# A change to a kernel

A Trainium2 kernel in raw Bass. Each change is traced through the code before it is run; then its result is given, and at the end why.

## The inputs

From the reference program:

~~~python
kernel_name = 'mk_cond_resid_d2_seqx_r4_a6ac93'
_drawn_inputs = setup_inputs
def setup_inputs(seed: int=0):
    np.random.seed(seed)
    _w = jnp.asarray
    def _rec_inputs():
        import jax
        import jax.numpy as jnp
        _rk = jax.random.key(seed)
        x = -0.000125 + 0.9999 * jax.random.normal(jax.random.fold_in(_rk, 1), (2, 1024, 256), jnp.float32)
        _lenS = 1024 - jax.random.randint(jax.random.fold_in(_rk, 7), (2,), 0, max(1, 1024 // 4) + 1, jnp.int32)
        _lenS2 = 1024 - jax.random.randint(jax.random.fold_in(_rk, 8), (2,), 0, max(1, 1024 // 4) + 1, jnp.int32)
        cond_1024 = 0.00513981 + 1.0024 * jax.random.normal(jax.random.fold_in(_rk, 11), (2, 256), jnp.float32)
        return (x, cond_1024)
    x, cond_1024 = _rec_inputs()
    def _L0_cond_setup():
        import jax, jax.numpy as jnp
        import numpy as np
        IN_FEATURES = 256
        OUT_FEATURES = 256
        BATCH = 32
        SEQ = 256
        EPS = 1e-08
        key = jax.random.key(seed)
        k1, k2, k3 = jax.random.split(key, 3)
        Efou = jax.random.normal(k1, (BATCH, SEQ, IN_FEATURES), dtype=jnp.float32)
        y = jax.random.normal(k2, (BATCH, IN_FEATURES), dtype=jnp.float32)
        weight = jax.random.normal(k3, (IN_FEATURES, OUT_FEATURES), dtype=jnp.float32)
        return {'Efou': Efou, 'y': y, 'weight': weight}
    _L0_cond_all = _L0_cond_setup()
    _L0_cond_in = {k: v for k, v in _L0_cond_all.items() if k in ('weight',)}
    del _L0_cond_all
    def _L1_cond_setup():
        import jax, jax.numpy as jnp
        import numpy as np
        import math
        N, T, D, H = (64, 128, 256, 256)
        key = jax.random.key(seed)
        k1, k2, k3, k4 = jax.random.split(key, 4)
        x = jax.random.normal(k1, (N, T, D), dtype=jnp.float32)
        h0 = jax.random.normal(k2, (N, H), dtype=jnp.float32)
        Wx = jax.random.normal(k3, (D, 4 * H), dtype=jnp.float32) / math.sqrt(D)
        Wh = jax.random.normal(k4, (H, 4 * H), dtype=jnp.float32) / math.sqrt(H)
        b = jnp.zeros((4 * H,), dtype=jnp.float32)
        return {'x': x, 'h0': h0, 'Wx': Wx, 'Wh': Wh, 'b': b}
    _L1_cond_all = _L1_cond_setup()
    _L1_cond_in = {k: v for k, v in _L1_cond_all.items() if k in ('Wx', 'Wh', 'b')}
    del _L1_cond_all
    return {'x': x, 'cond_1024': cond_1024, 'L0_cond_weight': _L0_cond_in['weight'], 'L1_cond_Wx': _L1_cond_in['Wx'], 'L1_cond_Wh': _L1_cond_in['Wh'], 'L1_cond_b': _L1_cond_in['b']}
def setup_inputs(seed=0):
    import zlib
    import numpy as np
    out = dict(_drawn_inputs(seed))
    spreads = {'L1_cond_b': (0.0, 0.355)}
    factors = {}
    for name, (base, spread) in spreads.items():
        noise = np.random.default_rng([zlib.crc32(name.encode()), seed]).standard_normal(out[name].shape)
        drawn = base * np.exp(spread * noise) if base else spread * noise
        out[name] = jnp.asarray(drawn.astype(out[name].dtype))
    for name, factor in factors.items():
        out[name] = (out[name] * factor).astype(out[name].dtype)
    return out
~~~

## The kernel

This version passes the check below. Lines that stand in the diff are not repeated here, as marked.

~~~python
from contextlib import ExitStack
import concourse.bass as bass
from concourse import mybir
F32 = mybir.dt.float32
F16 = mybir.dt.float16
BF16 = mybir.dt.bfloat16
U32 = mybir.dt.uint32
ALU = mybir.AluOpType
ACT = mybir.ActivationFunctionType
AX = mybir.AxisListType
P = 128
BANK = 512
UNROLL = 8
# ... lines 14 to 24 stand in the diff
    K = D // P
    M = wx.shape[1] // P
    G = M // K
# ... lines 28 to 33 stand in the diff
    with ExitStack() as ctx:
        def sb(name, shape, dt=F32):
            return ctx.enter_context(nc.sbuf_tensor(name, shape, dt))
        def sem(name):
            return ctx.enter_context(nc.semaphore(name))
        x_rows = sb("x_rows", [P, B * NT, D])
        w_sb = sb("w_sb", [P, K, D])
        wx_sb = sb("wx_sb", [P, K, G * D])
        wh_sb = sb("wh_sb", [P, K, G * D])
        small_rows = sb("small_rows", [NSMALL, P])
        ident = sb("ident", [P, P])
        ident_b = sb("ident_b", [P, P], BF16)
        ones_row = sb("ones_row", [1, P])
        small = sb("small", [P, NSMALL])
        ys = sb("ys", [P, B, K])
        ys2 = sb("ys2", [P, B, K])
        w2 = sb("w2", [P, K, D])
        wy = sb("wy", [P, B, K, D])
        var = sb("var", [P, CB])
        root = sb("root", [P, CB])
# ... lines 54 to 68 stand in the diff
        rest = sb("rest", [P, M * B, HALF])
        hring = sb("hring", [P, UNROLL, CB])
        sig_f = sb("sig_f", [P, CB])
        scan_in = sb("scan_in", [P, 6 * CB + 2 + 2])
        scan_a = scan_in[:, 0:3 * CB].rearrange("p (c s) -> p c s", s=3)
        scan_b = scan_in[:, 3 * CB + 2:6 * CB + 2].rearrange("p (c s) -> p c s", s=3)
        sig_ig = scan_in[:, 2:6 * CB + 2].rearrange("p (h c s) -> p h c s", h=2, s=3)[:, :, :, 0]
        scan_h = sb("scan_h", [P, CB, 3])
        h_parts = sb("h_parts", [P, 2, CB, 3], F16)
        y_cols = sb("y_cols", [P, B, UNROLL, K])
        y_rows = sb("y_rows", [P, QUAD])
        psum = ctx.enter_context(nc.psum_tensor("psum", [P, 8, BANK], F32))
        banks = [psum[:, i, :] for i in range(8)]
        sums = slice(2 * CB, 3 * CB)
        pre_f = banks[F_BANK][:, sums]
        pre_o = banks[O_BANK][:, 2 * CB:2 * CB + B]
        pre_g = banks[G_BANK][:, sums]
        pre_ig = psum[:, I_BANK:G_BANK + 1, sums]
        cell = banks[CELL][:, 0:3 * CB].rearrange("p (c s) -> p c s", s=3)
        s_x = [[sem(f"s_x{b}_{n}") for n in range(NB)] for b in range(B)]
        s_w, s_wx, s_wh, s_small = sem("s_w"), sem("s_wx"), sem("s_wh"), sem("s_small")
        s_zero, s_ident, s_identb, s_ones = sem("s_zero"), sem("s_ident"), sem("s_identb"), sem("s_ones")
        s_filled = sem("s_filled")
        s_act, s_dve = sem("s_act"), sem("s_dve")
        s_ys2, s_w2, s_wy = sem("s_ys2"), sem("s_w2"), sem("s_wy")
        s_wh2, s_wx2 = sem("s_wh2"), sem("s_wx2")
        s_wmax, s_scales = sem("s_wmax"), sem("s_scales")
# ... lines 96 to 101 stand in the diff
        hring_saved, pool_seen, store_seen = sem("hring_saved"), sem("pool_seen"), sem("store_seen")
        h_hi, h_lo, h_all = sem("h_hi"), sem("h_lo"), sem("h_all")
        f_mm, g_mm = sem("f_mm"), sem("g_mm")
        o0_mm, o_mm = sem("o0_mm"), sem("o_mm")
        f_sum, o0_sum = sem("f_sum"), sem("o0_sum")
        ig_in = sem("ig_in")
        f_act, o0_act, o_act = sem("f_act"), sem("o0_act"), sem("o_act")
        cell_in, c_done, t_done = sem("cell_in"), sem("c_done"), sem("t_done")
# ... lines 110 to 122 stand in the diff
        def read_out(g):
            who = groups[g][1]
            return (s_act if who == "act" else s_dve), sum(1 for _, e in groups[:g + 1] if e == who)
        def last_read(kind, n=None):
            found = {}
            for g, (what, who) in enumerate(groups):
                if what[0] == kind and (n is None or what[3] == n):
                    found[who] = read_out(g)
            return list(found.values())
        block = ctx.enter_context(nc.Block())
        @block.sync
# ... lines 134 to 145 stand in the diff
            sp.sem_inc(s_out, 2 * 16 * stores)
            with sp.Fori(0, NI) as i:
                sp.wait_ge(y_turned, i + 2)
                sp.sem_inc(store_seen, 1)
                for q in range(stores):
                    sp.dma_start(out_t[q, :, bass.ds(i * (UNROLL * K), UNROLL * K), :],
                                 y_rows[q * QUAD:(q + 1) * QUAD, :]).then_inc(s_out, 16)
            sp.wait_ge(s_out, 16 * stores * (NI + 2))
        @block.gpsimd
        def _(pool):
            nc.gpsimd.memset(ident[:, :], 0.0).then_inc(s_zero, 1)
            nc.gpsimd.memset(ones_row[:, :], 1.0).then_inc(s_ones, 1)
            pool.wait_ge(s_zero, 1)
            nc.gpsimd.affine_select(out=ident[:, :], in_=ident[:, :], compare_op=ALU.not_equal, fill=1.0,
# ... lines 160 to 166 stand in the diff
                return ap.rearrange("p (g c) s -> p g c s", g=G)
# ... lines 168 to 175 stand in the diff
                nc.gpsimd.tensor_tensor(res, src, parts(half, 0), ALU.subtract).then_inc(s_pool, 1)
                settle()
                nc.gpsimd.tensor_copy(parts(half, 1), res).then_inc(s_pool, 1)
                settle()
                nc.gpsimd.tensor_tensor(parts(half, 2), res, parts(half, 1), ALU.subtract).then_inc(ring_full, 1)
            def save(half, t0):
                columns = y_cols[:, :, half * HALF:(half + 1) * HALF, :].rearrange("p b s k -> p k b s")
                now = xt[:, :, :, bass.ds(t0, HALF)]
                nc.gpsimd.tensor_tensor(columns, now, hring[:, half * HALF:(half + 1) * HALF, :].rearrange("p s (k b) -> p k b s", b=B),
                                        ALU.add).then_inc(hring_saved, 1)
# ... lines 186 to 207 stand in the diff
                        pool.wait_ge(y_turned, i + 1)
                        pool.sem_inc(pool_seen, 1)
                    save(half, t + half * HALF)
            for half in range(2):
                pool.wait_ge(h_all, T - UNROLL + (half + 1) * HALF)
                if half == 0:
                    pool.wait_ge(y_turned, NI)
                save(half, T - UNROLL + half * HALF)
        @block.tensor
        def _(pe):
            def start_group(what):
                g = order[what]
                if g >= 8:
                    pe.wait_ge(*read_out(g - 8))
                return banks[g % 8]
            def mm(out_, lhs, rhs, first, last):
                return nc.tensor.matmul(out_, lhs, rhs, start=first, stop=last, skip_group_check=True)
            pe.wait_ge(s_ident, 1)
            pe.wait_ge(s_small, 32)
            nc.tensor.transpose(start_group(("small",))[:, 0:NSMALL], small_rows[:, :],
                                ident[0:NSMALL, 0:NSMALL]).then_inc(s_filled, 1)
            bank = start_group(("var",))
            pe.wait_ge(s_ys2, 1)
            pe.wait_ge(s_w2, 1)
            for m in range(K):
                for k in range(K):
                    last = mm(bank[:, m * B:(m + 1) * B], w2[:, k, m * P:(m + 1) * P], ys2[:, :, k], m == 0 and k == 0, k == K - 1)
            last.then_inc(s_filled, 1)
            def transpose_x(n):
                for b in range(B):
                    pe.wait_ge(s_x[b][n], 16)
                    for k in range(K):
                        bank = start_group(("xt", b, k, n))
                        for j in range(BANK // P):
# ... lines 242 to 256 stand in the diff
            h0 = small[:, 0:B * K].rearrange("p (b k) -> p b k", k=K)
            for m in range(M):
# ... lines 259 to 293 stand in the diff
                start = 2 * CB if bank == I_BANK else 0
                return banks[bank][:, start + B * first:start + B * last].rearrange("p (c b) -> p c b", b=B)
            def in_ring(gate, u, part, first, last):
                return ring[:, u, gate, part, B * first:B * last].rearrange("p (c b) -> p c b", b=B)
            def input_apart(gate, u, first, last):
                columns = apart(gate, first, last)
                mm(columns.rearrange("p c q b -> p q c b"), ident_b[:, :],
                   ring[:, u, gate, 0:2, B * first:B * last].rearrange("p q (c b) -> p q c b", b=B), True, True)
                return mm(columns[:, :, 0, :], ident_b[:, :], in_ring(gate, u, 2, first, last), False, True)
            def input_together(gate, bank, u, first, last):
                for part in range(3):
                    mm_ = mm(together(bank, first, last), ident_b[:, :], in_ring(gate, u, part, first, last), part == 0, True)
                return mm_
            def products(gate, bank, h_part, first, last):
                for c in range(first, last):
                    m = gate * K + c
                    for k in range(K):
                        for w_part in range(2):
                            mm_ = mm(together(bank, c, c + 1)[:, 0, :], wh_p[:, w_part, k, m * P:(m + 1) * P],
                                     h_parts[:, h_part, k * B:(k + 1) * B, 2], False, True)
                return mm_
            def products_apart(gate, first, last):
                for c in range(first, last):
                    m = gate * K + c
                    for k in range(K):
                        for w_part in range(2):
                            mm_ = mm(apart(gate, c, c + 1)[:, 0, :, :], wh_p[:, w_part, k, m * P:(m + 1) * P],
                                     h_parts[:, :, k * B:(k + 1) * B, 2], False, True)
                return mm_
            for gate_mm in (f_mm, g_mm, o0_mm, o_mm):
# ... lines 324 to 334 stand in the diff
                    input_apart(GATE_O, u, 0, 1)
# ... lines 336 to 341 stand in the diff
                    products_apart(GATE_F, 0, K).then_inc(f_mm, 1)
                    products_apart(GATE_G, 0, K).then_inc(g_mm, 1)
                    products(GATE_I, I_BANK, 1, 0, K).then_inc(ig_in, 1)
                    products_apart(GATE_O, 0, 1).then_inc(o0_mm, 1)
                    products(GATE_O, O_REST, 0, 1, K)
                    products(GATE_O, O_REST, 1, 1, K).then_inc(o_mm, 1)
        @block.vector
        def _(dve):
            chain = [0]
            def link(ins):
                chain[0] += 1
                ins.then_inc(s_chain, 1)
                dve.wait_ge(s_chain, chain[0])
            def group(what):
                dve.wait_ge(s_filled, order[what] + 1)
                return bank_of(what)
            dve.wait_ge(*read_out(order[("small",)]))
            link(nc.vector.tensor_scalar(ys[:, :, :], small[:, 0:B * K].rearrange("p (b k) -> p b k", k=K),
                                         1.0 / float(D) ** 0.5, None, ALU.mult))
# ... lines 361 to 372 stand in the diff
            bank = group(("var",))
            nc.vector.tensor_scalar(var[:, :], bank[:, 0:CB], EPS, None, ALU.add).then_inc(s_dve, 1)
            def read_x(n):
# ... lines 376 to 416 stand in the diff
            link(nc.vector.memset(scan_h[:, :, :], 0.0))
# ... lines 418 to 435 stand in the diff
            nc.vector.memset(cell, 0.0).then_inc(c_done, 1)
            def parts_of(gate, chunks):
                return banks[BANK_OF_GATE[gate]][:, 0:2 * B * chunks].rearrange("p (c q b) -> p c b q", b=B, q=2)
            def by_chunk(ap):
                return ap.rearrange("p (c b) -> p c b", b=B)
            def flat(ap):
                return ap.rearrange("p c s -> p (c s)")
            columns = y_cols[:, :, :, :].rearrange("p b s k -> p (b s k)")
            dve.sem_inc(f_sum, 1)
            dve.sem_inc(o0_sum, 1)
            with dve.Fori(0, NI) as i:
                t = i * UNROLL
                for u in range(UNROLL):
                    step = dve.snap(t + u + 2)
                    both = dve.snap((t + u + 1) * 2)
                    dve.wait_ge(f_mm, step)
                    nc.vector.tensor_reduce(by_chunk(pre_f), parts_of(GATE_F, K), AX.X, ALU.add).then_inc(f_sum, 1)
                    dve.wait_ge(g_mm, step)
                    nc.vector.tensor_reduce(by_chunk(pre_g), parts_of(GATE_G, K), AX.X, ALU.add).then_inc(ig_in, 1)
                    dve.wait_ge(f_act, step)
                    nc.vector.tensor_tensor(scan_b[:, :, 2], sig_f[:, :], cell[:, :, 2], ALU.mult).then_inc(cell_in, 1)
                    dve.wait_ge(o0_mm, step)
                    nc.vector.tensor_reduce(by_chunk(pre_o), parts_of(GATE_O, 1), AX.X, ALU.add).then_inc(o0_sum, 1)
                    dve.wait_ge(cell_in, both)
                    nc.vector.tensor_tensor_scan(flat(cell), flat(scan_a), flat(scan_b),
                                                 0.0, ALU.mult, ALU.add).then_inc(c_done, 1)
                    dve.wait_ge(t_done, step)
                    nc.vector.scalar_tensor_tensor(out=h_parts[:, 0, :, 2], in0=scan_h[:, :, 1], scalar=2.0 ** H_SCALE,
                                                   in1=scan_h[:, :, 2], op0=ALU.mult, op1=ALU.mult).then_inc(h_hi, 1)
                    dve.wait_ge(h_hi, step)
                    nc.vector.tensor_tensor_scan(flat(h_parts[:, 1, :, :]), flat(scan_h[:, :, :]), flat(h_parts[:, 0, :, :]),
                                                 0.0, ALU.mult, ALU.subtract).then_inc(h_lo, 1)
                    if u % HALF == 0:
                        dve.wait_ge(hring_saved, 2 * i + u // HALF + 1)
                    nc.vector.tensor_tensor(hring[:, u, :], scan_h[:, :, 1], scan_h[:, :, 2], ALU.mult).then_inc(h_all, 1)
                    if u == HALF:
                        dve.wait_ge(s_out, (i + 1) * (16 * (P // QUAD)))
                        nc.vector.transpose(y_rows[:, :], columns).then_inc(y_turned, 1)
            dve.wait_ge(hring_saved, 2 + 2 * NI)
            dve.wait_ge(s_out, 16 * (P // QUAD) * (NI + 1))
            nc.vector.transpose(y_rows[:, :], columns).then_inc(y_turned, 1)
        @block.scalar
        def _(act):
            act.dma_start(w_sb[:, :, :], w.rearrange("(k p) o -> p k o", p=P)).then_inc(s_w, 16)
            def group(what):
                act.wait_ge(s_filled, order[what] + 1)
                return bank_of(what)
            bank = group(("small",))
            nc.scalar.copy(small[:, :], bank[:, 0:NSMALL]).then_inc(s_act, 1)
            def read_x(n):
                for b in range(B):
                    bank = group(("xt", b, 1, n))
                    nc.scalar.copy(xt[:, 1, b, n * BANK:(n + 1) * BANK], bank[:, :]).then_inc(s_act, 1)
            def load_tables():
                nc.scalar.activation(sig_f[:, 0:1], scales[:, 0:1], ACT.Sigmoid).then_inc(s_table, 1)
                nc.scalar.activation(sig_f[:, 1:2], scales[:, 0:1], ACT.Tanh).then_inc(o_act, 1)
            act.wait_ge(*read_out(order[("var",)]))
            nc.scalar.activation(root[:, :], var[:, :], ACT.Sqrt).then_inc(s_var, 1)
# ... lines 494 to 516 stand in the diff
                    act.wait_ge(f_sum, step)
                    nc.scalar.activation(sig_f[:, :], pre_f, ACT.Sigmoid, scale=unscale).then_inc(f_act, 1)
                    act.wait_ge(ig_in, both)
                    nc.scalar.activation(sig_ig, pre_ig, ACT.Sigmoid, scale=unscale).then_inc(cell_in, 1)
                    act.wait_ge(o0_sum, step)
                    nc.scalar.activation(scan_h[:, 0:B, 1], pre_o, ACT.Sigmoid, scale=unscale).then_inc(o0_act, 1)
                    act.wait_ge(o_mm, step)
# ... lines 524 to 529 stand in the diff
    import numpy as _np
    import concourse.bacc as _bacc
    from concourse import mybir as _mybir
    from concourse.bass_utils import run_bass_kernel_spmd as _run
    nc = _bacc.Bacc("TRN2", target_bir_lowering=False, num_devices=1)
    arrays, args = {}, []
    for name in _INS:
        a = _np.ascontiguousarray(inputs[name])
        arrays[f"in_{name}_dram"] = a
        args.append(nc.dram_tensor(f"in_{name}_dram", a.shape, _mybir.dt.from_np(a.dtype), kind="ExternalInput").ap())
    for i, (shape, dtype) in enumerate(_OUTS):
        dt = _mybir.dt.from_np(_np.dtype(dtype))
        args.append(nc.dram_tensor(f"out_{i}_dram", shape, dt, kind="ExternalOutput").ap())
    cond_resid_lstm(nc, *args)
    r = _run(nc, [arrays], core_ids=[0])
    got = tuple(r.results[0][f"out_{i}_dram"] for i in range(len(_OUTS)))
    return got[0]
~~~

## The check

Each version is built for the chip and then run in the instruction-level simulator with its race detector on. The run must end, and the outputs must be finite and agree with the reference within bounds. A version can fail by a data race, a semaphore race, a deadlock, NaN or inf, wrong values, a read of memory that it has not written, or a refusal by the build. The simulator fills memory that was never written with NaN and refuses most reads of bytes that still belong to an earlier tile.

## Change 1, to the kernel above

~~~diff
--- before.py
+++ after.py
@@ -14,11 +14,13 @@
 HALF = UNROLL // 2
 EPS = 1e-8
 QUAD = 32
+LEAD = 17
+AHEAD = 2 * LEAD
 H_SCALE = 12
 W_TOP = 14
 EXPONENT = 0x7F800000
 GATE_I, GATE_F, GATE_O, GATE_G = range(4)
-I_BANK, G_BANK, F_BANK, O_BANK, O_REST, CELL, FREE, FREE_TOO = range(8)
+I_BANK, G_BANK, F_BANK, O_BANK, O_REST, CELL, X_BANK, UNUSED = range(8)
 BANK_OF_GATE = (I_BANK, F_BANK, O_BANK, G_BANK)
 def cond_resid_lstm(nc, x, cond, w, wx, wh, bias, out):
     B, T, D = x.shape
@@ -28,6 +30,8 @@
     CB = K * B
     NT = T // P
     NI = T // UNROLL
+    ITEMS = M * B
+    assert NI == (T // P) * ITEMS and LEAD == ITEMS + 1 and ITEMS & (ITEMS - 1) == 0 and NI & (NI - 1) == 0 and B == 2
     NB = T // BANK
     NSMALL = B * K + M
     assert D == K * P and G == 4 and T % BANK == 0 and T % UNROLL == 0
@@ -54,15 +58,20 @@
         d0 = sb("d0", [P, CB])
         d_tmp = sb("d_tmp", [P, 3, CB])
         d_sb = sb("d_sb", [P, CB])
-        wmax = sb("wmax", [P, 1])
-        wmax1 = sb("wmax1", [1, 2])
-        scales_row = sb("scales_row", [1, 2])
-        scales = sb("scales", [P, 2])
+        wmax = sb("wmax", [P, 2])
+        wmax1 = sb("wmax1", [1, 4])
+        scales_row = sb("scales_row", [1, 4])
+        scales = sb("scales", [P, 4])
+        x_unit = sb("x_unit", [P, 1])
         w_scale = sb("w_scale", [P, 1])
         bias_s = sb("bias_s", [P, M])
         h0wh = sb("h0wh", [P, M, B])
         xt = sb("xt", [P, K, B, T])
-        xw = sb("xw", [P, M, B, T])
+        xw = sb("xw", [P, NI, P])
+        wx_s = sb("wx_s", [P, K, G * D])
+        wx_p = sb("wx_p", [P, 2, K, G * D], F16)
+        x_p = sb("x_p", [P, 3, K, B, T], BF16)
+        x_rest = sb("x_rest", [P, K, B, AHEAD * UNROLL - P])
         wh_s = sb("wh_s", [P, K, G * D])
         wh_p = sb("wh_p", [P, 2, K, G * D], F16)
         ring = sb("ring", [P, UNROLL, G, 3, CB], BF16)
@@ -96,6 +105,8 @@
         s_chain = sem("s_chain")
         s_bias, s_var, s_whs = sem("s_bias"), sem("s_var"), sem("s_whs")
         s_wh_hi, s_wh_lo, s_start = sem("s_wh_hi"), sem("s_wh_lo"), sem("s_start")
+        s_wx_hi, s_wxs, s_wx_lo = sem("s_wx_hi"), sem("s_wxs"), sem("s_wx_lo")
+        x_split, x_mm, x_read, act_seen = sem("x_split"), sem("x_mm"), sem("x_read"), sem("act_seen")
         s_table = sem("s_table")
         s_pool = sem("s_pool")
         ring_full, ring_used = sem("ring_full"), sem("ring_used")
@@ -110,13 +121,12 @@
         y_turned, s_out = sem("y_turned"), sem("s_out")
         def per_bank(kind, n):
             return [((kind, b, k, n), "act" if kind == "xt" and k else "dve") for b in range(B) for k in range(K)]
-        groups = [(("small",), "act"), (("var",), "dve"), (("h0wh",), "dve"), (("wmax",), "dve")]
-        groups += per_bank("xt", 0) + [(("scales",), "dve")]
-        for n in range(1, NB):
+        groups = [(("small",), "act"), (("var",), "dve")]
+        for n in range(NB):
             groups += per_bank("xt", n)
-        for n in range(NB):
-            groups += per_bank("x1", n)
-        groups += [(("xw", b, m, n), "act" if m % 2 else "dve") for n in range(NB) for b in range(B) for m in range(M)]
+        first_x1 = per_bank("x1", 1)
+        groups += per_bank("x1", 0) + [(("wmax",), "dve")] + first_x1[:K] + [(("scales",), "dve")] + first_x1[K:]
+        groups += [(("h0wh",), "dve")] + [(("xw", v), "dve") for v in range(LEAD)]
         order = {what: g for g, (what, _) in enumerate(groups)}
         def bank_of(what):
             return banks[order[what] % 8]
@@ -134,12 +144,12 @@
         def _(sp):
             sp.dma_start(small_rows[0:B * K, :], cond.rearrange("b (k p) -> (b k) p", p=P)).then_inc(s_small, 16)
             sp.dma_start(small_rows[B * K:NSMALL, :], bias.rearrange("(m p) -> m p", p=P)).then_inc(s_small, 16)
-            sp.dma_start(wh_sb[:, :, :], wh.rearrange("(k p) o -> p k o", p=P)).then_inc(s_wh, 16)
             tiles = BANK // P
             for n in range(NB):
                 for b in range(B):
                     sp.dma_start(x_rows[:, b * NT + n * tiles:b * NT + (n + 1) * tiles, :],
                                  x[b, n * BANK:(n + 1) * BANK].rearrange("(n p) d -> p n d", p=P)).then_inc(s_x[b][n], 16)
+            sp.dma_start(wh_sb[:, :, :], wh.rearrange("(k p) o -> p k o", p=P)).then_inc(s_wh, 16)
             sp.dma_start(wx_sb[:, :, :], wx.rearrange("(k p) o -> p k o", p=P)).then_inc(s_wx, 16)
             out_t = out.rearrange("b t (k q i) -> q b (t k) i", k=K, i=QUAD)
             stores = P // QUAD
@@ -160,7 +170,13 @@
                                     base=0, pattern=[[-1, P]], channel_multiplier=1).then_inc(s_ident, 1)
             pool.wait_ge(s_ident, 1)
             nc.gpsimd.tensor_copy(ident_b[:, :], ident[:, :]).then_inc(s_identb, 1)
-            xw_t = xw[:, :, :, :].rearrange("p m b t -> p (m b) t")
+            def xw_of_step(t0):
+                block, inside = t0 // P, t0 % P
+                if not isinstance(t0, int):
+                    block, inside = pool.snap(block * ITEMS), pool.snap(inside)
+                else:
+                    block = block * ITEMS
+                return xw[:, bass.ds(block, ITEMS), bass.ds(inside, HALF)]
             def parts(half, part):
                 return ring[:, half * HALF:(half + 1) * HALF, :, part, :].rearrange("p s g c -> p g c s")
             def by_gate(ap):
@@ -168,8 +184,9 @@
             def settle():
                 pool.wait_ge(s_pool, 1)
                 pool.sem_inc(s_pool, -1)
-            def split(half, t0):
-                src = by_gate(xw_t[:, :, bass.ds(t0, HALF)])
+            def split(half, turn):
+                t0 = pool.snap(turn * UNROLL + half * HALF) if not isinstance(turn, int) else turn * UNROLL + half * HALF
+                src = by_gate(xw_of_step(t0))
                 res = by_gate(rest[:, :, :])
                 nc.gpsimd.tensor_copy(parts(half, 0), src).then_inc(s_pool, 1)
                 settle()
@@ -186,22 +203,34 @@
             nc.gpsimd.memset(y_cols[:, :, :, :], 0.0).then_inc(hring_saved, 2)
             pool.wait_ge(s_wx, 16)
             nc.gpsimd.tensor_scalar(wx_sb[:, :, GATE_G * D:G * D], wx_sb[:, :, GATE_G * D:G * D], 2.0, None, ALU.mult).then_inc(s_wx2, 1)
-            pool.wait_ge(s_whs, 1)
-            pool.wait_ge(s_wh_hi, 1)
-            nc.gpsimd.tensor_tensor(wh_p[:, 1, :, :], wh_s[:, :, :], wh_p[:, 0, :, :], ALU.subtract).then_inc(s_wh_lo, 1)
-            for s, v in last_read("xw", 0):
+            for s, v in last_read("xw"):
                 pool.wait_ge(s, v)
             pool.wait_ge(s_start, 1)
             split(0, 0)
-            split(1, HALF)
-            for s, v in last_read("xw"):
-                pool.wait_ge(s, v)
+            split(1, 0)
+            def split_x(turn):
+                t0 = pool.snap(((turn + AHEAD) % NI) * UNROLL)
+                now = xt[:, :, :, bass.ds(t0, UNROLL)].rearrange("p k b t -> p (k b) t")
+                res = x_rest[:, :, :, 0:UNROLL].rearrange("p k b t -> p (k b) t")
+                part = [x_p[:, q, :, :, bass.ds(t0, UNROLL)].rearrange("p k b t -> p (k b) t") for q in range(3)]
+                nc.gpsimd.tensor_copy(part[0], now).then_inc(s_pool, 1)
+                settle()
+                nc.gpsimd.tensor_tensor(res, now, part[0], ALU.subtract).then_inc(s_pool, 1)
+                settle()
+                nc.gpsimd.tensor_copy(part[1], res).then_inc(s_pool, 1)
+                settle()
+                nc.gpsimd.tensor_tensor(part[2], res, part[1], ALU.subtract).then_inc(x_split, 1)
             with pool.Fori(0, NI - 1) as i:
                 t = i * UNROLL
                 for half in range(2):
                     pool.wait_ge(ring_used, 1)
                     pool.sem_inc(ring_used, -1)
-                    split(half, t + UNROLL + half * HALF)
+                    if half == 0:
+                        pool.wait_ge(x_read, i + 1)
+                        pool.sem_inc(pool_seen, 1)
+                    split(half, i + 1)
+                    if half == 0:
+                        split_x(i)
                     pool.wait_ge(h_all, t + (half + 1) * HALF)
                     pool.sem_inc(pool_seen, 1)
                     if half == 0:
@@ -242,15 +271,29 @@
                             last = nc.tensor.transpose(bank[:, j * P:(j + 1) * P],
                                                        x_rows[:, b * NT + n * (BANK // P) + j, k * P:(k + 1) * P], ident[:, :])
                         last.then_inc(s_filled, 1)
-            def project_x(n):
+            def project_x(n, batches):
                 for s, v in last_read("xt", n):
                     pe.wait_ge(s, v)
-                for b in range(B):
+                for b in batches:
                     for m in range(K):
                         bank = start_group(("x1", b, m, n))
                         for k in range(K):
                             last = mm(bank[:, :], wy[:, b, k, m * P:(m + 1) * P], xt[:, k, b, n * BANK:(n + 1) * BANK], k == 0, k == K - 1)
                         last.then_inc(s_filled, 1)
+            for n in range(NB):
+                transpose_x(n)
+            pe.wait_ge(s_wy, B * K)
+            project_x(0, range(B))
+            bank = start_group(("wmax",))
+            pe.wait_ge(s_wmax, 2)
+            nc.tensor.transpose(bank[0:1, 0:P], wmax[:, 0:1], ident[:, :])
+            nc.tensor.transpose(bank[0:1, P:2 * P], wmax[:, 1:2], ident[:, :]).then_inc(s_filled, 1)
+            project_x(1, [0])
+            bank = start_group(("scales",))
+            pe.wait_ge(s_scales, 4)
+            pe.wait_ge(s_ones, 1)
+            mm(bank[:, 0:4], ones_row[:, :], scales_row[:, :], True, True).then_inc(s_filled, 1)
+            project_x(1, range(1, B))
             bank = start_group(("h0wh",))
             pe.wait_ge(s_wh2, 1)
             pe.wait_ge(*read_out(order[("small",)]))
@@ -259,35 +302,24 @@
                 for k in range(K):
                     last = mm(bank[:, m * B:(m + 1) * B], wh_sb[:, k, m * P:(m + 1) * P], h0[:, :, k], m == 0 and k == 0, k == K - 1)
             last.then_inc(s_filled, 1)
-            bank = start_group(("wmax",))
-            pe.wait_ge(s_wmax, 1)
-            nc.tensor.transpose(bank[0:1, 0:P], wmax[:, :], ident[:, :]).then_inc(s_filled, 1)
-            transpose_x(0)
-            bank = start_group(("scales",))
-            pe.wait_ge(s_scales, 2)
-            pe.wait_ge(s_ones, 1)
-            mm(bank[:, 0:2], ones_row[:, :], scales_row[:, :], True, True).then_inc(s_filled, 1)
-            for n in range(1, NB):
-                transpose_x(n)
-            pe.wait_ge(s_wy, B * K)
-            for n in range(NB):
-                project_x(n)
             pe.wait_ge(s_wx, 16)
             pe.wait_ge(s_wx2, 1)
-            for n in range(NB):
-                for s, v in last_read("x1", n):
-                    pe.wait_ge(s, v)
-                for b in range(B):
-                    for m in range(M):
-                        bank = start_group(("xw", b, m, n))
-                        for k in range(K):
-                            last = mm(bank[:, :], wx_sb[:, k, m * P:(m + 1) * P], xt[:, k, b, n * BANK:(n + 1) * BANK], k == 0, k == K - 1)
-                        last.then_inc(s_filled, 1)
+            for s, v in last_read("x1", 0):
+                pe.wait_ge(s, v)
+            for v in range(LEAD):
+                block, m, b = v // ITEMS, (v // B) % M, v % B
+                bank = start_group(("xw", v))
+                for k in range(K):
+                    last = mm(bank[:, 0:P], wx_sb[:, k, m * P:(m + 1) * P], xt[:, k, b, block * P:(block + 1) * P], k == 0, k == K - 1)
+                last.then_inc(s_filled, 1)
             for s, v in last_read("xw"):
                 pe.wait_ge(s, v)
             pe.wait_ge(s_wh_hi, 1)
             pe.wait_ge(s_wh_lo, 1)
             pe.wait_ge(s_identb, 1)
+            pe.wait_ge(s_wx_hi, 1)
+            pe.wait_ge(s_wx_lo, 1)
+            pe.wait_ge(c_done, 1)
             def apart(gate, first, last):
                 return banks[BANK_OF_GATE[gate]][:, 2 * B * first:2 * B * last].rearrange("p (c q b) -> p c q b", q=2, b=B)
             def together(bank, first, last):
@@ -324,11 +356,28 @@
                 pe.sem_inc(gate_mm, 1)
             with pe.Fori(0, NI) as i:
                 t = i * UNROLL
+                item = pe.snap((i + LEAD) % NI)
+                weights = pe.snap(((item // B) % M) * P)
+                rows = pe.snap((item % B) * T + (item // ITEMS) * P)
+                terms = [(k, w_part, x_part) for k in range(K) for w_part in range(2) for x_part in range(3)]
+                def project(n):
+                    k, w_part, x_part = terms[n]
+                    return mm(banks[X_BANK][:, 0:P], wx_p[:, w_part, k, bass.ds(weights, P)],
+                              x_p[:, x_part, k, :, :].rearrange("p b t -> p (b t)")[:, bass.ds(rows, P)], n == 0, n == len(terms) - 1)
+                done = 0
                 for u in range(UNROLL):
                     if u % HALF == 0:
                         pe.wait_ge(ring_full, 2 * i + u // HALF + 1)
+                    if u == 0:
+                        pe.wait_ge(x_split, i + 1)
+                        pe.wait_ge(x_read, i + 1)
+                    pe.wait_ge(f_act, t + u + 1)
+                    input_apart(GATE_F, u, 0, K)
+                    last = project(done)
+                    done += 1
+                    if done == len(terms):
+                        last.then_inc(x_mm, 1)
                     pe.wait_ge(c_done, t + u + 1)
-                    input_apart(GATE_F, u, 0, K)
                     input_apart(GATE_G, u, 0, K)
                     input_together(GATE_I, I_BANK, u, 0, K)
                     pe.wait_ge(o_act, t + u + 1)
@@ -336,6 +385,9 @@
                     last = input_together(GATE_O, O_REST, u, 1, K)
                     if u % HALF == HALF - 1:
                         last.then_inc(ring_used, 1)
+                    if u % 2 == 0:
+                        project(done)
+                        done += 1
                     pe.wait_ge(h_hi, t + u + 1)
                     products(GATE_I, I_BANK, 0, 0, K)
                     pe.wait_ge(h_lo, t + u + 1)
@@ -361,12 +413,6 @@
             nc.vector.tensor_tensor(ys2[:, :, :], ys[:, :, :], ys[:, :, :], ALU.mult).then_inc(s_ys2, 1)
             dve.wait_ge(s_w, 16)
             nc.vector.tensor_tensor(w2[:, :, :], w_sb[:, :, :], w_sb[:, :, :], ALU.mult).then_inc(s_w2, 1)
-            dve.wait_ge(s_wh, 16)
-            nc.vector.tensor_scalar(wh_sb[:, :, GATE_G * D:G * D], wh_sb[:, :, GATE_G * D:G * D], 2.0, None, ALU.mult).then_inc(s_wh2, 1)
-            nc.vector.tensor_scalar(small[:, B * K + GATE_G * K:NSMALL], small[:, B * K + GATE_G * K:NSMALL],
-                                    2.0, None, ALU.mult).then_inc(s_wh2, 1)
-            dve.wait_ge(s_wh2, 2)
-            nc.vector.tensor_reduce(wmax[:, :], wh_sb[:, :, :], AX.XY, ALU.max, apply_absolute_value=True).then_inc(s_wmax, 1)
             for b in range(B):
                 for k in range(K):
                     nc.vector.tensor_scalar(wy[:, b, k, :], w_sb[:, k, :], ys[:, b, k:k + 1], None, ALU.mult).then_inc(s_wy, 1)
@@ -376,41 +422,61 @@
                 for b in range(B):
                     bank = group(("xt", b, 0, n))
                     nc.vector.tensor_copy(xt[:, 0, b, n * BANK:(n + 1) * BANK], bank[:, :]).then_inc(s_dve, 1)
-            def add_projection(n):
+            def add_projection(n, batches):
                 for s, v in last_read("xt", n):
                     dve.wait_ge(s, v)
-                for b in range(B):
+                for b in batches:
                     dve.wait_ge(s_filled, order[("x1", b, K - 1, n)] + 1)
                     for m in range(K):
                         now = xt[:, m, b, n * BANK:(n + 1) * BANK]
                         nc.vector.scalar_tensor_tensor(out=now, in0=bank_of(("x1", b, m, n))[:, :], scalar=d_sb[:, m * B + b:m * B + b + 1],
                                                        in1=now, op0=ALU.mult, op1=ALU.add).then_inc(s_dve, 1)
-            bank = group(("h0wh",))
-            nc.vector.tensor_copy(h0wh[:, :, :], bank[:, 0:M * B].rearrange("p (m b) -> p m b", b=B)).then_inc(s_dve, 1)
+            read_x(0)
             dve.wait_ge(s_var, 1)
             link(nc.vector.reciprocal(d0[:, :], root[:, :]))
             link(nc.vector.tensor_tensor(d_tmp[:, 0, :], d0[:, :], d0[:, :], ALU.mult))
             link(nc.vector.tensor_tensor(d_tmp[:, 1, :], d_tmp[:, 0, :], var[:, :], ALU.mult))
             link(nc.vector.tensor_scalar(d_tmp[:, 2, :], d_tmp[:, 1, :], -0.5, 1.5, ALU.mult, ALU.add))
             link(nc.vector.tensor_tensor(d_sb[:, :], d_tmp[:, 2, :], d0[:, :], ALU.mult))
+            for n in range(1, NB):
+                read_x(n)
+            dve.wait_ge(s_wh, 16)
+            nc.vector.tensor_scalar(wh_sb[:, :, GATE_G * D:G * D], wh_sb[:, :, GATE_G * D:G * D], 2.0, None, ALU.mult).then_inc(s_wh2, 1)
+            nc.vector.tensor_scalar(small[:, B * K + GATE_G * K:NSMALL], small[:, B * K + GATE_G * K:NSMALL],
+                                    2.0, None, ALU.mult).then_inc(s_wh2, 1)
+            dve.wait_ge(s_wh2, 2)
+            nc.vector.tensor_reduce(wmax[:, 0:1], wh_sb[:, :, :], AX.XY, ALU.max, apply_absolute_value=True).then_inc(s_wmax, 1)
+            dve.wait_ge(s_wx, 16)
+            dve.wait_ge(s_wx2, 1)
+            nc.vector.tensor_reduce(wmax[:, 1:2], wx_sb[:, :, :], AX.XY, ALU.max, apply_absolute_value=True).then_inc(s_wmax, 1)
+            add_projection(0, range(B))
+            for q, v in last_read("x1", 0):
+                dve.wait_ge(q, v)
+            soon = slice(P, AHEAD * UNROLL)
+            link(nc.vector.tensor_copy(x_p[:, 0, :, :, soon], xt[:, :, :, soon]))
+            link(nc.vector.tensor_tensor(x_rest[:, :, :, :], xt[:, :, :, soon], x_p[:, 0, :, :, soon], ALU.subtract))
+            link(nc.vector.tensor_copy(x_p[:, 1, :, :, soon], x_rest[:, :, :, :]))
+            nc.vector.tensor_tensor(x_p[:, 2, :, :, soon], x_rest[:, :, :, :], x_p[:, 1, :, :, soon], ALU.subtract).then_inc(x_split, 1)
             bank = group(("wmax",))
-            nc.vector.tensor_reduce(wmax1[:, 0:1], bank[0:1, 0:P], AX.X, ALU.max).then_inc(s_dve, 1)
+            nc.vector.tensor_reduce(wmax1[:, 0:2], bank[0:1, 0:2 * P].rearrange("p (w n) -> p w n", w=2), AX.X, ALU.max).then_inc(s_dve, 1)
             dve.wait_ge(*read_out(order[("wmax",)]))
-            link(nc.vector.tensor_scalar(wmax1[:, 0:1], wmax1[:, 0:1], 4.0, None, ALU.max))
-            link(nc.vector.tensor_scalar(wmax1[:, 0:1].bitcast(U32), wmax1[:, 0:1].bitcast(U32), EXPONENT, None, ALU.bitwise_and))
-            link(nc.vector.tensor_scalar(wmax1[:, 1:2].bitcast(U32), wmax1[:, 0:1].bitcast(U32), EXPONENT, None, ALU.bitwise_xor))
-            nc.vector.tensor_scalar(scales_row[:, 0:1], wmax1[:, 1:2], 2.0 ** (W_TOP - 1 + H_SCALE), None, ALU.mult).then_inc(s_scales, 1)
+            link(nc.vector.tensor_scalar(wmax1[:, 0:2], wmax1[:, 0:2], 4.0, None, ALU.max))
+            link(nc.vector.tensor_scalar(wmax1[:, 0:2].bitcast(U32), wmax1[:, 0:2].bitcast(U32), EXPONENT, None, ALU.bitwise_and))
+            link(nc.vector.tensor_scalar(wmax1[:, 2:4].bitcast(U32), wmax1[:, 0:2].bitcast(U32), EXPONENT, None, ALU.bitwise_xor))
+            nc.vector.tensor_scalar(scales_row[:, 0:1], wmax1[:, 2:3], 2.0 ** (W_TOP - 1 + H_SCALE), None, ALU.mult).then_inc(s_scales, 1)
             nc.vector.tensor_scalar(scales_row[:, 1:2], wmax1[:, 0:1], 2.0 ** -(W_TOP + H_SCALE), None, ALU.mult).then_inc(s_scales, 1)
-            read_x(0)
+            nc.vector.tensor_scalar(scales_row[:, 2:3], wmax1[:, 3:4], 2.0 ** (W_TOP - 1), None, ALU.mult).then_inc(s_scales, 1)
+            nc.vector.tensor_scalar(scales_row[:, 3:4], wmax1[:, 1:2], 2.0 ** -W_TOP, None, ALU.mult).then_inc(s_scales, 1)
+            add_projection(1, [0])
             bank = group(("scales",))
-            nc.vector.tensor_copy(scales[:, :], bank[:, 0:2]).then_inc(s_dve, 1)
+            nc.vector.tensor_copy(scales[:, :], bank[:, 0:4]).then_inc(s_dve, 1)
             dve.wait_ge(*read_out(order[("scales",)]))
             nc.vector.tensor_scalar(w_scale[:, :], scales[:, 0:1], 2.0 ** -H_SCALE, None, ALU.mult).then_inc(s_bias, 1)
             nc.vector.tensor_scalar(bias_s[:, :], small[:, B * K:NSMALL], scales[:, 0:1], None, ALU.mult).then_inc(s_bias, 1)
-            for n in range(1, NB):
-                read_x(n)
-            for n in range(NB):
-                add_projection(n)
+            nc.vector.tensor_tensor(x_unit[:, :], scales[:, 0:1], scales[:, 3:4], ALU.mult).then_inc(s_bias, 1)
+            add_projection(1, range(1, B))
+            bank = group(("h0wh",))
+            nc.vector.tensor_copy(h0wh[:, :, :], bank[:, 0:M * B].rearrange("p (m b) -> p m b", b=B)).then_inc(s_dve, 1)
             link(nc.vector.memset(scan_in[:, :], 0.0))
             nc.vector.memset(scan_a[:, :, 1], 2.0)
             nc.vector.memset(scan_b[:, :, 1], -1.0)
@@ -418,18 +484,22 @@
             link(nc.vector.memset(h_parts[:, :, :, :], 0.0))
             nc.vector.memset(h_parts[:, 0, :, 0], -2.0 ** H_SCALE).then_inc(h_hi, 1)
             dve.wait_ge(h_hi, 1)
-            dve.wait_ge(s_bias, 2)
-            for n in range(NB):
-                for b in range(B):
-                    for m in range(0, M, 2):
-                        bank = group(("xw", b, m, n))
-                        nc.vector.tensor_scalar(xw[:, m, b, n * BANK:(n + 1) * BANK], bank[:, :], scales[:, 0:1],
-                                                bias_s[:, m:m + 1], ALU.mult, ALU.add).then_inc(s_dve, 1)
-                if n == 0:
-                    for s, v in last_read("xw", 0):
-                        dve.wait_ge(s, v)
-                    nc.vector.scalar_tensor_tensor(out=xw[:, :, :, 0], in0=h0wh[:, :, :], scalar=scales[:, 0:1],
-                                                   in1=xw[:, :, :, 0], op0=ALU.mult, op1=ALU.add).then_inc(s_start, 1)
+            dve.wait_ge(s_bias, 3)
+            def read_xw(v):
+                bank = group(("xw", v))
+                m = (v // B) % M
+                nc.vector.tensor_scalar(xw[:, v, :], bank[:, 0:P], scales[:, 0:1], bias_s[:, m:m + 1], ALU.mult, ALU.add).then_inc(s_dve, 1)
+            for v in range(LEAD):
+                read_xw(v)
+            dve.wait_ge(*read_out(order[("xw", ITEMS - 1)]))
+            nc.vector.scalar_tensor_tensor(out=xw[:, 0:ITEMS, 0], in0=h0wh[:, :, :].rearrange("p m b -> p (m b)"), scalar=scales[:, 0:1],
+                                           in1=xw[:, 0:ITEMS, 0], op0=ALU.mult, op1=ALU.add).then_inc(s_start, 1)
+            dve.wait_ge(s_wh_hi, 1)
+            dve.wait_ge(s_whs, 1)
+            nc.vector.tensor_tensor(wh_p[:, 1, :, :], wh_s[:, :, :], wh_p[:, 0, :, :], ALU.subtract).then_inc(s_wh_lo, 1)
+            dve.wait_ge(s_wx_hi, 1)
+            dve.wait_ge(s_wxs, 1)
+            nc.vector.tensor_tensor(wx_p[:, 1, :, :], wx_s[:, :, :], wx_p[:, 0, :, :], ALU.subtract).then_inc(s_wx_lo, 1)
             for s, v in last_read("xw"):
                 dve.wait_ge(s, v)
             nc.vector.memset(pre_f, 0.0).then_inc(h_lo, 1)
@@ -494,23 +564,22 @@
             for n in range(NB):
                 read_x(n)
             act.wait_ge(s_wh2, 1)
-            act.wait_ge(s_bias, 2)
+            act.wait_ge(s_bias, 3)
             nc.scalar.activation(wh_p[:, 0, :, :], wh_sb[:, :, :], ACT.Copy, scale=w_scale[:, :]).then_inc(s_wh_hi, 1)
             nc.scalar.activation(wh_s[:, :, :], wh_sb[:, :, :], ACT.Copy, scale=w_scale[:, :]).then_inc(s_whs, 1)
-            for n in range(NB):
-                for b in range(B):
-                    for m in range(1, M, 2):
-                        bank = group(("xw", b, m, n))
-                        nc.scalar.activation(xw[:, m, b, n * BANK:(n + 1) * BANK], bank[:, :], ACT.Identity,
-                                             bias=bias_s[:, m:m + 1], scale=scales[:, 0:1]).then_inc(s_act, 1)
-                        if n == NB - 1 and b == B - 1 and m == 1:
-                            load_tables()
+            act.wait_ge(s_wx2, 1)
+            nc.scalar.activation(wx_p[:, 0, :, :], wx_sb[:, :, :], ACT.Copy, scale=scales[:, 2:3]).then_inc(s_wx_hi, 1)
+            nc.scalar.activation(wx_s[:, :, :], wx_sb[:, :, :], ACT.Copy, scale=scales[:, 2:3]).then_inc(s_wxs, 1)
+            load_tables()
             unscale = act.alloc_register("unscale")
             act.reg_load(unscale, scales[0:1, 1:2].bitcast(U32))
             act.sem_inc(f_act, 1)
             act.sem_inc(t_done, 1)
+            act.sem_inc(x_read, 1)
             with act.Fori(0, NI) as i:
                 t = i * UNROLL
+                item = act.snap((i + LEAD) % NI)
+                chunk = act.snap((item // B) % M)
                 for u in range(UNROLL):
                     step = act.snap(t + u + 2)
                     both = act.snap((t + u + 1) * 2)
@@ -524,6 +593,11 @@
                     nc.scalar.activation(scan_h[:, B:CB, 1], banks[O_REST][:, B:CB], ACT.Sigmoid, scale=unscale).then_inc(o_act, 1)
                     act.wait_ge(c_done, step)
                     nc.scalar.activation(scan_h[:, :, 2], cell[:, :, 2], ACT.Tanh).then_inc(t_done, 1)
+                    if u == UNROLL - 1:
+                        act.wait_ge(x_mm, i + 1)
+                        act.sem_inc(act_seen, 1)
+                        nc.scalar.activation(xw[:, bass.ds(item, 1), :].rearrange("p n t -> p (n t)"), banks[X_BANK][:, 0:P], ACT.Identity,
+                                             bias=bias_s[:, bass.ds(chunk, 1)], scale=x_unit[:, :]).then_inc(x_read, 1)
 _INS = ['x', 'cond_1024', 'L0_cond_weight', 'L1_cond_Wx', 'L1_cond_Wh', 'L1_cond_b']
 _OUTS = [((2, 1024, 256), 'float32')]
 def kernel(**inputs):
~~~

### Trace

1. Hunks in order, with B=2, T=1024, D=256, K=2, G=4, M=8, CB=4, NI=128, NB=2:
- Constants: LEAD=17, AHEAD=34; bank 6 becomes `X_BANK`; ITEMS=16.
- Buffers: `wmax`, `wmax1`, `scales_row`, `scales` widen; `xw` becomes [P,128,128]; `wx_s`, `wx_p`, `x_p`, `x_rest`, `x_unit` are new.
- Semaphores: `s_wx_hi`, `s_wxs`, `s_wx_lo`, `x_split`, `x_mm`, `x_read`, `act_seen`.
- `groups`: new order, 17 `xw` groups of 128 columns.
- sync: the `wh` load moves behind `x`.
- gpsimd: `xw_of_step`, `split`, new `split_x`; the `wh_p` low part leaves this engine.
- tensor: prologue reordered; loop gains `project` in bank 6, and the F input moves before the `c_done` wait.
- vector: prologue reordered; writes `x_p` columns 128 to 271, both weight low parts and 17 `xw` items.
- scalar: makes the `wx_p` high part; loop writes one `xw` item per trip.

2. Space and asserts. `xw` stays 128*128*4 = 64 KiB. New per partition: `wx_s` 8, `wx_p` 8, `x_p` 24, `x_rest` 2.25 KiB. With `x_rows` 16, `xt` 16, the `wx`/`wh` buffers and the rest, the visible sum is near 180 KiB, far below 208. NI = 8*16, LEAD = 17 and the powers of two satisfy the assert.

3. Group numbering: small 0, var 1, xt 2–9, x1 of n=0 10–13, wmax 14, x1 n=1 b=0 15–16, scales 17, x1 n=1 b=1 18–19, h0wh 20, xw 21–37. PE issues exactly in that order, one `s_filled` each. DVE increments `s_dve` as var, two xt, two xt, four x1, wmax, two x1, scales, two x1, h0wh, 17 xw. This matches the list, so each `read_out` value names the right read.

4. Can the prologue deadlock? PE at wmax (14) waits for group 6's read and `s_wmax` 2. DVE makes both maxima before `add_projection(0, ...)`, after `s_wh`, `s_wx` and Pool's `s_wx2`, none of which needs PE. Scales (17) needs `s_scales` 4, which needs wmax and groups 10–13, all filled earlier. Groups 18 and 19 need reads 10 and 11, done in `add_projection(0, ...)`. ACT waits `s_bias` 3, made by three DVE instructions after scales. DVE waits `s_wh_hi`, `s_whs`, `s_wx_hi`, `s_wxs` only after its `xw` reads, and ACT needs nothing later. No cycle.

5. Prologue data. `add_projection` rewrites `xt` only after `s_filled` of the last x1 for that batch. The `soon` copy waits for `last_read("x1", 0)`, and columns 128–271 lie inside n=0. The `xw` matmuls use blocks 0 and 1, also n=0, and wait likewise. The `s_start` operation waits for xw item 15; column 0 of items 0–15 is m*2+b, matching `h0wh`.

6. Scales: a `wx` maximum below 4 gives 4.0, exponent 129; the xor leaves 126, or 2^-1. `scales[:,2]` = 2^12, `scales[:,3]` = 4*2^-14 = 2^-12; they cancel. `x_unit` is recurrent scale times 2^-12, and ACT adds `bias_s`, already scaled. DVE instead uses `scales[:,0:1]` with unsplit weights. The two forms agree.

7. Does `project` run all terms? There are 2*2*3 = 12. Counts per u: 2,3,5,6,8,9,11,12. The twelfth falls on the first call at u=7, where `last.then_inc(x_mm, 1)` is tested. Start is set only for n=0; the Trainium skill (PSUM) says first_mm clears the output's whole bank and no other, and bank 6 has no other group in the loop. Closed.

8. Bank 6 between PE and ACT: ACT waits `x_mm` i+1, reads, and raises `x_read` to i+2. PE trip i waits `x_read` i+1: trip 0 uses the initial 1, trip 1 needs 2 from ACT trip 0. The earlier users of bank 6 are covered by `last_read("xw")` and the pre-loop `c_done` wait. ACT's read needs only earlier PE work, so no cycle.

9. Are `x_p` columns present? DVE covers turns 16–33 and makes `x_split` 1; Pool trip i adds turn i+34 and makes i+2. PE trip i reads block (i+17)//16, whose last turn is at most i+32; `x_split` i+1 covers turns through i+33. Trip 15: item 32, block 2, turns 32–47, covered through 48. Trip 111: item 0, turns 0–15, written by Pool trips 94–109. Last trip 127 waits 128, which is 1 plus Pool's 127 trips. Meanwhile Pool writes only turns from i+34 on, outside the block read.

10. Could Pool's early `x_split` stand in for DVE's? Pool first waits all `xw` reads on DVE's later `s_dve`. VectorE is strict FIFO per the Trainium skill, so the DVE increment precedes. The same wait frees `x_rest`.

11. `xw` for Pool: trip i reads turn i+1 after `x_read` i+1, meaning ACT trips through i-1. Turn 16 at trip 15 needs item 31, written at ACT trip 14, `x_read` 16: exact. ACT trip i writes block (i+17)//16, one beyond block (i+1)//16 that Pool may be reading. Wrapped items 0–16 at trips 111–127 replace blocks 0 and 1, long consumed. `(g c)` of 16 items gives c = k*2+b, the ring's order.

12. The early F input: `input_apart(GATE_F, ...)` now follows `f_act` t+u+1. At step s this is the sigmoid of step s-1, which followed `f_sum`; both readers of the F bank are done. Step 0 would meet the initial increment early, while DVE still clears `pre_f`; the new `pe.wait_ge(c_done, 1)` before the loop closes that. The ring is guarded by `ring_full`.

13. Does Pool stall PE? `split_x` precedes the `h_all` wait, so PE trip i+1 gets `x_split` without awaiting its own output. `ring_used` still comes after the O input of u=3 and 7. No cycle.

14. Operand legality. `wx_p` is F16 against `x_p` BF16; the Trainium skill does not forbid the mix. Dynamic ranges: item at most 127, weights 896+128, rows 1920+128, `split_x` 1016+8, all inside. `inside` is t0 % 128, a multiple of 4, at most 124+4; a bound ignoring multiples would give 131, and whether the builder does so is not visible. `bias_s[:, ds(chunk,1)]` is a register-addressed pointer scalar, equally undecided by the printed lines.

15. No ordering or value fault appears. The riskiest new access is PE's read of `x_p` ahead of Pool, closed by `pe.wait_ge(x_split, i + 1)`. The remaining doubt is a build refusal over a dynamic or mixed operand. The forecast is a pass.

Verdict before the run: it passes the check (chance of passing: 77 in 100).

### Result

The version passed the check. It also gave the right result on a Trainium2 chip.

## Why change 1 passed

A near version failed with a data race:

~~~text
PsumBankConflict: PSUM bank conflict (core 0): PE WRITE(psum) and the earlier DVE WRITE(psum) both use PSUM bank 2, partitions 0-31, and nothing orders them: the earlier instruction is DVE instruction #73 and engine PE is only synchronized with DVE instructions through #72.
Prior Instruction I-1186 : DVE Memset wait:S[s_dve]>=33 out=[dt.float32@psum_set+1032:[[4096, 128], [1, 4]]] mode=Const constant=0  update:S[h_lo]++1
[cut]
~~~

From that version to this one:

~~~diff
--- before.py
+++ after.py
@@ -320,4 +320,5 @@
             pe.wait_ge(s_wx_hi, 1)
             pe.wait_ge(s_wx_lo, 1)
+            pe.wait_ge(c_done, 1)
             def apart(gate, first, last):
                 return banks[BANK_OF_GATE[gate]][:, 2 * B * first:2 * B * last].rearrange("p (c q b) -> p c q b", q=2, b=B)
~~~

The place that could break most easily is the first trip's F input. Before the change, `input_apart(GATE_F, u, 0, K)` stood behind `pe.wait_ge(c_done, t + u + 1)`. Now only the waits on `ring_full`, `x_split`, `x_read` and `f_act` precede it in the loop. At t=0, u=0, `f_act` >= 1 is met by `act.sem_inc(f_act, 1)`, which does not wait for DVE's clear of the bank.

DVE meanwhile runs `nc.vector.memset(pre_f, 0.0).then_inc(h_lo, 1)`. Bank 2 is `F_BANK`; the message's offset 1032 is 2*512+8, so the memset covers columns 8 to 11 and the F matmuls cover 0 to 7. The bytes differ but the bank is shared, and the Trainium skill (PSUM) says a TensorE write with a VectorE write on one bank and quadrant collides even at disjoint columns. That rule decides the case.

In the near version PE was synchronized only through DVE #72, likely the tensor_tensor that raises `s_wx_lo`, and #73 is the memset. The message's `s_dve` >= 33 fits `last_read("xw")`: 16 earlier reads plus 17. The printed part of the message does not identify the PE instruction, but the first F input is PE's first write to bank 2 after its wait on `s_wx_lo`. The added `pe.wait_ge(c_done, 1)` waits for the `cell` memset, later on DVE's queue. Later steps have `f_act` rise only after `f_sum` and the sigmoid.

The trace in hindsight. The forecast was right. Step 12 decided it: it named the early `f_act` increment, the `pre_f` clear and the `c_done` wait that closes them, which the near version's message confirms. It did not say that `c_done` covers the clear because the `cell` memset comes later on DVE. Step 15 ranked the `x_p` read as riskiest instead. Recounted: `s_dve` 33, the term counts, turns 16–33 and Pool trips 94–109. The result settles step 14's doubts: the F16 with BF16 matmul, the dynamic ranges and the register-addressed `bias_s` are accepted, and the version ran right on the chip.

To carry over. When a PSUM write is moved ahead of a wait, check whether that wait also ordered the first trip after another engine's initial clear of the same bank, even at other columns, since a pre-incremented semaphore lets the first trip straight through.
